# A change to a kernel

A Trainium2 kernel in raw Bass. Each change is traced through the code before it is run; then its result is given, and at the end why.

## The inputs

From the reference program:

~~~python
kernel_name = 'mk_xattn_ffn_d2_seqx_r4_7e9017'
~~~

The reference program's inputs, by name, type and shape:

~~~text
x: float32 [16, 512, 256]
ctx_1024: float32 [16, 64, 256]
mask_Bx1xSxS2_fk0: float32 [16, 1, 512, 64]
mask_Bx1xSxS2_ik1: int32 [16, 1, 512, 64]
L0_xattn_Wq: float32 [256, 256]
L0_xattn_bq: float32 [256]
L0_xattn_Wk: float32 [256, 256]
L0_xattn_bk: float32 [256]
L0_xattn_Wv: float32 [256, 256]
L0_xattn_bv: float32 [256]
L0_xattn_Wo: float32 [256, 256]
L0_xattn_bo: float32 [256]
L0_ffn_w_gate: float32 [768, 256]
L0_ffn_w_up: float32 [768, 256]
L0_ffn_w_down: float32 [256, 768]
L1_xattn_Wo: float32 [256, 256]
L1_xattn_bo: float32 [256]
L1_ffn_gate_w: float32 [16, 256]
L1_ffn_e_bias: float32 [16]
L1_ffn_gate_proj: float32 [16, 128, 256]
L1_ffn_up_proj: float32 [16, 128, 256]
L1_ffn_down_proj: float32 [16, 256, 128]
L1_ffn_shared_gate_w: float32 [128, 256]
L1_ffn_shared_up_w: float32 [128, 256]
L1_ffn_shared_down_w: float32 [256, 128]
~~~

## The kernel

This version passes the check below. Parts that the changes do not touch are left out, as marked.

~~~python
from contextlib import ExitStack
import concourse.bass as bass
from concourse import mybir
P = 128
F32, F16, BF16 = mybir.dt.float32, mybir.dt.float16, mybir.dt.bfloat16
I32, I16, U16 = mybir.dt.int32, mybir.dt.int16, mybir.dt.uint16
ALU, ACT, AX = mybir.AluOpType, mybir.ActivationFunctionType, mybir.AxisListType
RMAX = bass.bass_isa.ReduceOp.max
B, S, D = 16, 512, 256
KEYS, HEADS, HD = 64, 16, 16
NT = B * S // P
TPB = S // P
KC = D // P
HPP = P // HD
PAIRS = HEADS // 2
VC = HD + 1
# ... lines 17 to 19 left out
NE, INTER = 16, 128
GROUPS, PER_GROUP, TOPK_GROUP, TOP_K, SCALING = 4, 4, 2, 4, 2.5
WS = 64.0
QMAX = 32767.0
EPS = 1e-5
PASSES = ((0, 0), (0, 1), (1, 0))
def bc(ap, axis, n):
    a = ap.unsqueeze(axis)
    shape = list(a.shape)
    shape[axis] = n
    return a.to_broadcast(shape)
class Tiles:
    def __init__(self, count, unroll, lead, depth):
        self.count, self.unroll, self.lead, self.depth = count, unroll, lead, depth
    def run(self, eng, step):
        for n in range(self.lead):
            step(n // self.unroll, n % self.unroll, lambda lag, n=n: 0 <= n - lag < self.count)
        with eng.Fori(self.lead // self.unroll, self.count // self.unroll) as r:
            for j in range(self.unroll):
                step(r, j, lambda lag: True)
        for n in range(self.count, self.count + self.depth):
            step(n // self.unroll, n % self.unroll, lambda lag, n=n: 0 <= n - lag < self.count)
def since(value, least=1):
    return not isinstance(value, int) or value >= least
def wait(eng, sem, value):
    if since(value):
        eng.wait_ge(sem, value)
class Chain:
    def __init__(self, eng, sem):
        self.eng, self.sem, self.n = eng, sem, 0
# ... lines 50 to 53 left out
class Stage:
    cleared = []
    def __init__(self, nc, name):
        self.nc, self.name, self.ctx, self.sems = nc, name, ExitStack(), []
# ... lines 58 to 61 left out
        for sem in self.sems:
            self.nc.gpsimd.sem_clear(sem)
        for sem in Stage.cleared:
# ... lines 65 to 67 left out
    def sb(self, name, shape, dt):
        return self.ctx.enter_context(self.nc.sbuf_tensor(f"{self.name}_{name}", shape, dt))
    def sem(self, name):
        self.sems.append(self.nc.alloc_semaphore(f"{self.name}_{name}"))
        return self.sems[-1]
def constants(nc, g):
    with Stage(nc, "const") as st:
        zeroed = st.sem("zeroed")
        written = st.sem("written")
        with nc.Block() as block:
            @block.gpsimd
            def _(pool):
# ... lines 80 to 82 left out
                nc.gpsimd.affine_select(out=g.ident32[:, :], in_=g.ident32[:, :], compare_op=ALU.not_equal,
                                        fill=1.0, base=0, pattern=[[-1, P]], channel_multiplier=1).then_inc(written, 1)
                nc.gpsimd.affine_select(out=g.head_mask[:, :, :], in_=g.head_mask[:, :, :], compare_op=ALU.is_ge,
                                        fill=0.0, base=0, pattern=[[-HD, HPP], [0, KEYS]],
                                        channel_multiplier=1).then_inc(written, 1)
                pool.wait_ge(written, 2)
                nc.gpsimd.affine_select(out=g.head_mask[:, :, :], in_=g.head_mask[:, :, :], compare_op=ALU.is_ge,
                                        fill=0.0, base=HD - 1, pattern=[[HD, HPP], [0, KEYS]],
# ... lines 91 to 96 left out
def finish_stats(nc, eng, g, side, sems):
    steps, var_ready, std_ready, done = sems
    if side == "act":
        eng.wait_ge(var_ready, 1)
        nc.scalar.activation(g.rstd[:, :], g.var[:, :], ACT.Sqrt).then_inc(std_ready, 1)
        return
    chain = Chain(eng, steps)
    even_m, even_v = g.stats[:, :, 1], g.stats[:, :, 2]
    odd_m, odd_v = g.stats[:, :, 4], g.stats[:, :, 5]
    chain(nc.vector.tensor_tensor(g.mean[:, :], even_m, odd_m, ALU.add))
    chain(nc.vector.tensor_scalar(g.mean[:, :], g.mean[:, :], 0.5, None, ALU.mult))
    chain(nc.vector.tensor_tensor(g.var[:, :], even_m, odd_m, ALU.subtract))
    chain(nc.vector.tensor_tensor(g.var[:, :], g.var[:, :], g.var[:, :], ALU.mult))
    chain(nc.vector.tensor_scalar(g.var[:, :], g.var[:, :], 0.25, EPS, ALU.mult, ALU.add))
    chain(nc.vector.tensor_tensor(g.rstd[:, :], even_v, odd_v, ALU.add))
# ... lines 112 to 118 stand in the diff
        ctx_parts = st.sb("ctx_parts", [P, 2, KC, B * KEYS], F16)
        w_raw = st.sb("w_raw", [P, 4, KC, D], F32)
        loaded = {k: st.sem(f"loaded_{k}") for k in ("ctx", "w", "bias", "ctx_dup")}
        x_loaded = [st.sem(f"x_loaded{b}") for b in range(B if layer == 0 else 0)]
        split_hi, split_lo = st.sem("split_hi"), st.sem("split_lo")
        zeroed, ones_set = st.sem("zeroed"), st.sem("ones_set")
# ... lines 125 to 135 stand in the diff
            targets = [wq, wo, wkv[:, 0], wkv[:, 1]]
        else:
            ctx_dup = st.sb("ctx_dup", [P, B, D], F32)
            k_parts = ctx_parts
            names = ["L1_xattn_WoT"]
            targets = [wo]
        NW = len(names)
        with nc.Block() as block:
            @block.sync
            def _(sp):
# ... lines 146 to 155 stand in the diff
                        sp.dma_start(v_bias[KEYS * e:KEYS * (e + 1)],
                                     bv[e:e + 1].to_broadcast([KEYS, PAIRS, HD])).then_inc(loaded["bias"], 16)
                    for b in range(B):
                        sp.dma_start(g.res[:, TPB * b:TPB * (b + 1), :],
                                     io["x"][b].rearrange("(t p) d -> p t d", p=P)).then_inc(x_loaded[b], 16)
                else:
# ... lines 162 to 170 stand in the diff
                    col = e * VC + HD
                    nc.gpsimd.memset(vbd[KEYS * e:KEYS * (e + 1), :, :, col:col + 1], 1.0).then_inc(ones_set, 1)
            @block.scalar
            def _(act):
                act.wait_ge(loaded["ctx"], 16)
                nc.scalar.copy(ctx_parts[:, 0], ctx_t[:, :, :]).then_inc(split_hi, 1)
                for n in range(NW):
                    act.wait_ge(loaded["w"], 16 * NW)
                    nc.scalar.mul(targets[n][:, 0], w_raw[:, n], WS).then_inc(split_hi, 1)
                if layer == 0:
                    for h in range(KC):
# ... lines 182 to 188 stand in the diff
            @block.tensor
            def _(pe):
                if layer:
# ... lines 192 to 201 left out
                for b in range(B):
                    if b >= 4:
                        pe.wait_ge(v_stored, 2 * (b - 3))
                    for e in range(2):
                        for k in range(KC):
                            w = [wkv[:, 1, i, k, :].rearrange("c (p e d) -> c e p d", e=2, d=HD)[:, e] for i in range(2)]
                            for i, (a, m) in enumerate(PASSES):
                                last = nc.tensor.matmul(ps[KEYS * e:KEYS * (e + 1), 4 + b % 4, 0:PAIRS * HD],
                                                        ctx_parts[:, a, k, KEYS * b:KEYS * (b + 1)], w[m],
                                                        start=(k == 0 and i == 0), stop=(k == KC - 1 and i == 2))
# ... lines 212 to 217 stand in the diff
                    dve.wait_ge(split_hi, n + 2)
# ... lines 219 to 225 stand in the diff
                        raw = w_raw[:, n, :, :].rearrange("p k n -> p (k n)")
                        nc.vector.tensor_scalar(raw, ps[:, n], 1.0 / WS, key_bias[:, h:h + 1], ALU.mult, ALU.add).then_inc(k_lo, 1)
                        dve.wait_ge(k_lo, 2 * n + 1)
                        nc.vector.tensor_tensor(k_parts[:, 1, h, 512 * c:512 * (c + 1)], raw,
                                                k_parts[:, 0, h, 512 * c:512 * (c + 1)], ALU.subtract).then_inc(k_lo, 1)
# ... lines 231 to 238 left out
                if layer == 0:
                    for b in range(B):
                        dve.wait_ge(v_product, b + 1)
                        for e in range(2):
                            rows = slice(KEYS * e, KEYS * (e + 1))
                            nc.vector.scalar_tensor_tensor(
                                vbd[rows, b, :, VC * e:VC * e + HD],
                                ps[rows, 4 + b % 4, 0:PAIRS * HD].rearrange("p (a d) -> p a d", d=HD), 1.0 / WS,
                                v_bias[rows], ALU.mult, ALU.add).then_inc(v_stored, 1)
# ... lines 248 to 253 left out
                else:
                    dve.wait_ge(loaded["ctx_dup"], 32)
                    for e in range(2):
                        rows = slice(KEYS * e, KEYS * (e + 1))
                        nc.vector.tensor_copy(vbd[rows, :, :, VC * e:VC * e + HD],
# ... lines 259 to 267 stand in the diff
        probs = st.sb("probs", [P, 4, HEADS, KEYS], F32)
        probs_t = st.sb("probs_t", [P, 2, PAIRS, P], F32)
        row_max = st.sb("row_max", [P, 4, HEADS], F32)
        row_sum = st.sb("row_sum", [P, 2, HEADS], F32)
        heads_out = st.sb("heads_out", [P, 2, D], F32)
# ... lines 273 to 279 stand in the diff
            mask = st.sb("mask", [P, TPB, KEYS], I32)
# ... lines 281 to 289 stand in the diff
        ps_s = ps[:, 1:3, :].rearrange("p a (h k) -> p (a h) k", k=KEYS)
# ... lines 291 to 297 stand in the diff
                by_tile = io[f"mask{layer}"].rearrange("(t p) k -> t p k", p=P)
                for t in range(TPB):
# ... lines 300 to 306 stand in the diff
                        sp.dma_start(io["x1_spill"][:, c - 1], res[:, bass.ds((c - 1) * TPB, TPB), :]).then_inc(s["stored"], 16)
                if layer == 0:
                    sp.wait_ge(s["residual"], B * TPB)
                    sp.dma_start(io["x1_spill"][:, B - 1], res[:, (B - 1) * TPB:, :]).then_inc(s["stored"], 16)
                    sp.wait_ge(s["stored"], 16 * B)
            @block.gpsimd
# ... lines 313 to 343 stand in the diff
                                    last = nc.tensor.matmul(ps_q[:, m], wq[:, a, k, P * m:P * (m + 1)],
# ... lines 345 to 368 stand in the diff
                                                        start=(layer == 0 and i == 0), stop=(i == 2))
                        last.then_inc(s["scores"], 1)
# ... lines 371 to 489 stand in the diff
                        nc.vector.reciprocal(row_sum[:, slot], ps_v[:, :, HD]).then_inc(s["recip"], 1)
                        dve.wait_ge(s["recip"], u + 1)
# ... lines 492 to 501 stand in the diff
(M_H, M_G, M_U, M_V, M_O, S_H, INV_H, K_G, S_G, K_U, K_V, K_O, K_OUT, TMP, S_U, S_V) = range(16)
def col(g, c):
    return g.scal[:, c:c + 1]
# ... lines 505 to 510 left out
def ffn_prep(nc, g, io, w_gu, w_d, h_parts_t, scratch):
    NB = NI * D // QB
    WCOLS = NI * D
    with Stage(nc, "quant") as st:
        raw = scratch[:, 0:6 * WCOLS].bitcast(F32).rearrange("p (t n) -> p t n", t=3)
        ratio = scratch[:, 6 * WCOLS:8 * WCOLS].bitcast(F32)
        w_parts = scratch[:, 8 * WCOLS:10 * WCOLS].bitcast(F16).rearrange("p (a n) -> p a n", a=2)
        block_max = st.sb("block_max", [P, NB], F32)
# ... lines 519 to 531 stand in the diff
        with nc.Block() as block:
            @block.sync
            def _(sp):
                for n, name in enumerate(("w_gate", "w_up")):
                    sp.dma_start(raw[:, n].rearrange("p (i d) -> p i d", d=D),
                                 io[f"L0_ffn_{name}"].rearrange("(i p) d -> p i d", p=P)).then_inc(s["raw_loaded"], 16)
                sp.dma_start(raw[:, 2].rearrange("p (r i) -> p r i", r=KC),
                             io["L0_ffn_w_down"].rearrange("(r p) i -> p r i", p=P)).then_inc(s["raw_loaded"], 16)
                sp.wait_ge(s["raw_loaded"], 48)
            @block.gpsimd
            def _(pool):
                pool.wait_ge(s["row_peak"], 1)
                nc.gpsimd.partition_all_reduce(col(g, M_H), row_peak[:, :], P, RMAX).then_inc(s["all_peak"], 1)
# ... lines 545 to 556 stand in the diff
                    src = ps16[4 + n % 4][:, 0:FF]
                    part, q = (n % 4) // 2, n % 2
# ... lines 559 to 562 left out
                    nc.scalar.copy(dst, src).then_inc(s["w_stored"], 1)
                def step(r, j, live):
                    if live(0):
                        c = 2 * r + j
                        act.wait_ge(s["h_int"], c + 1)
                        wait(act, s["h_t"], c - 1)
                        nc.scalar.copy(h_split[:, j, 0], h_int[:, j]).then_inc(s["h_hi"], 1)
# ... lines 570 to 578 left out
            def _(pe):
# ... lines 580 to 592 left out
                def step(r, j, live):
                    if live(1):
                        c, slot = 2 * r + j - 1, (j - 1) % 2
                        pe.wait_ge(s["h_lo"], c + 1)
# ... lines 597 to 603 left out
                        last.then_inc(s["h_t"], 1)
                pipe.run(pe, step)
            @block.vector
            def _(dve):
# ... lines 608 to 615 stand in the diff
                    chain(nc.vector.tensor_reduce(block_max[:, :], blocks, AX.X, ALU.max, apply_absolute_value=True))
                    chain(nc.vector.tensor_scalar(block_step[:, :], block_max[:, :], 1.0 / 7.0, 1e-12, ALU.mult, ALU.max))
                    chain(nc.vector.reciprocal(block_inv[:, :], block_step[:, :]))
# ... lines 619 to 622 left out
                    if t:
                        dve.wait_ge(s["w_t"], 4 * t)
                    chain(nc.vector.tensor_scalar(w_parts[:, 0], ratio, WS, None, ALU.mult))
                    nc.vector.scalar_tensor_tensor(w_parts[:, 1], ratio, WS, w_parts[:, 0], ALU.mult,
                                                   ALU.subtract).then_inc(s["w_split"], 1)
# ... lines 628 to 644 left out
                        nc.vector.tensor_tensor(h_split[:, j, 1], h_int[:, j], h_split[:, j, 0], ALU.subtract).then_inc(s["h_lo"], 1)
# ... lines 646 to 653 left out
def ffn_peaks(nc, g, w_gu, h_parts_t):
    pipe = Tiles(NC, 1, 1, 0)
# ... lines 656 to 692 left out
def ffn_gate(nc, g, w_gu, h_parts_t, gate_int):
    pipe = Tiles(NC, 1, 1, 0)
# ... lines 695 to 720 left out
                        act.sem_inc(s["held"], 1)
# ... lines 722 to 753 left out
def ffn_up(nc, g, io, w_gu, h_parts_t, gate_int):
    pipe = Tiles(NC, 1, 1, 0)
    with Stage(nc, "up") as st:
# ... lines 757 to 761 left out
        stored = [st.sem(f"up_stored{n}") for n in range(PAIR_I)]
        s = {k: st.sem(k) for k in ("product", "up_int", "sig", "sig_int", "gate_int", "value", "peak", "row_peak",
                                    "all_peak", "steps")}
        with nc.Block() as block:
# ... lines 766 to 783 left out
            def _(act):
                def step(r, j, live):
                    for n in range(PAIR_I):
                        u = PAIR_I * r + n
                        wait(act, s["peak"], u - PAIR_I + 1)
                        nc.scalar.activation(sig[:, n], gate_int(n)[:, :, bass.ds(r * S, S)], ACT.Sigmoid,
                                             scale=col(g, S_G)).then_inc(s["sig"], 1)
# ... lines 791 to 793 left out
                        nc.scalar.activation(up_int[:, n], g.psum[:, 2 * n:2 * n + 2, :], ACT.Identity,
                                             scale=col(g, K_U)).then_inc(s["up_int"], 1)
# ... lines 796 to 827 left out
def ffn_down(nc, g, io, w_d, gate_int, res):
    pipe = Tiles(NC, 2, 2, 0)
    with Stage(nc, "down") as st:
        up_int = st.sb("up_int", [P, PAIR_I, 2, S], I16)
        o_int = st.sb("o_int", [P, PAIR_I, 2, S], I16)
        o_parts = st.sb("o_parts", [P, PAIR_I, 2, 2, S], F16)
# ... lines 834 to 877 left out
                    nc.vector.tensor_tensor(o_parts[:, n, 1], o_int[:, n], o_parts[:, n, 0], ALU.subtract).then_inc(s["o_lo"], 1)
# ... lines 879 to 904 left out
def moe_prep(nc, g, io, res, h_t):
    HT, LO = range(1, 3)
    NX = NE * NT
    pipe = Tiles(NT, 4, 8, LO)
    with Stage(nc, "route") as st:
        normed = st.sb("normed", [P, 4, D], F32)
# ... lines 911 to 913 left out
        scores = st.sb("scores", [P, NT, NE], F32)
# ... lines 915 to 923 left out
        sems = (st.sem("stat_steps"), st.sem("var_ready"), st.sem("std_ready"), st.sem("rstd_ready"))
        s = {k: st.sem(k) for k in ("loaded", "gate_hi", "gate_lo", "normed", "h_t", "h_hi", "h_lo", "logits",
                                    "logits_out", "scores", "steps")}
# ... lines 927 to 1032 left out
def moe(nc, g, io, res, h_t):
    WN = 2 * KC * INTER + D
    HALF = 2
    with Stage(nc, "moe") as st:
# ... lines 1037 to 1041 left out
        raw_loaded = [st.sem(f"raw_loaded{n}") for n in range(2)]
# ... lines 1043 to 1161 left out
def build(nc, io, upto=99):
    Stage.cleared = []
    with ExitStack() as ctx:
        def sb(name, shape, dt):
            return ctx.enter_context(nc.sbuf_tensor(name, shape, dt))
        g = Shared()
        g.psum = ctx.enter_context(nc.psum_tensor("psum", [P, 8, 512], F32))
        g.ident32 = sb("ident32", [P, P], F32)
        g.ident16 = sb("ident16", [P, P], F16)
        g.identb = sb("identb", [P, P], BF16)
        g.head_mask = sb("head_mask", [P, HPP, KEYS], F16)
        g.stats = sb("stats", [P, NT, 6], F32)
# ... lines 1174 to 1180 stand in the diff
        g.scal = sb("scal", [P, 16], F32)
        g.res = sb("res", [P, NT, D], F32)
        wide = sb("wide", [P, NT * 2 * KC * P], F16)
        constants(nc, g)
        wide_rows = wide[:, :].bitcast(F32).rearrange("p (t d) -> p t d", d=D)
        res_words = g.res[:, :, :].rearrange("p t d -> p (t d)")
        shape = dict(a=2, b=B, m=KC, h=HPP)
        def attend(layer, res, kbd):
            with nc.sbuf_tensor(f"values{layer}", [P, B, PAIRS, 2 * VC], F32) as vbd:
# ... lines 1190 to 1193 left out
        with Stage(nc, "ffn") as st:
# ... lines 1195 to 1199 left out
            with nc.sbuf_tensor("w_gu", [P, 2, 2, KC, FF], F16) as w_gu:
# ... lines 1201 to 1210 left out
        with nc.sbuf_tensor("expert_w", [P, NE + 1, NT], F32) as g.expert_w:
            h_t = res_words.bitcast(F16).rearrange("p (a k n) -> p a k n", a=2, k=KC)
            moe_prep(nc, g, io, wide_rows, h_t)
            moe(nc, g, io, wide_rows, h_t)
def dump(nc, io, rows):
    with nc.semaphore("dumped") as sem, nc.Block() as block:
# ... lines 1217 to 1242 left out
def program(nc, arrays, upto=99):
    io = {k: nc.dram_tensor(k, v.shape, mybir.dt.from_np(v.dtype), kind="ExternalInput").ap() for k, v in arrays.items()}
    io["x1_spill"] = nc.dram_tensor("x1_spill", (P, B, TPB, D), F32, kind="Internal").ap()
    io["up_spill"] = nc.dram_tensor("up_spill", (P, NC, PAIR_I, 2, S), I16, kind="Internal").ap()
    if upto != 99:
        io["dbg"] = nc.dram_tensor("dbg", (P, NT, D), F32, kind="ExternalOutput").ap()
    io["out"] = nc.dram_tensor("out", (B, S, D), F32, kind="ExternalOutput").ap()
# ... lines 1250 to 1256 left out
    return run(nc, [arrays], core_ids=[0]).results[0]["out"]
~~~

## The check

Each version is built for the chip and then run in the instruction-level simulator with its race detector on. The run must end, and the outputs must be finite and agree with the reference within bounds. A version can fail by a data race, a semaphore race, a deadlock, NaN or inf, wrong values, a read of memory that it has not written, or a refusal by the build. The simulator fills memory that was never written with NaN and refuses most reads of bytes that still belong to an earlier tile.

## Change 1, to the kernel above

~~~diff
--- before.py
+++ after.py
@@ -112,7 +112,8 @@
     chain(nc.vector.tensor_scalar(g.rstd[:, :], g.rstd[:, :], 1.0 / D, None, ALU.mult))
     nc.vector.tensor_tensor(g.var[:, :], g.var[:, :], g.rstd[:, :], ALU.add).then_inc(var_ready, 1)
     eng.wait_ge(std_ready, 1)
-    nc.vector.reciprocal(g.rstd[:, :], g.rstd[:, :]).then_inc(done, 1)
+    chain(nc.vector.reciprocal(g.rstd[:, :], g.rstd[:, :]))
+    nc.vector.scalar_tensor_tensor(g.shift[:, :], g.mean[:, :], -1.0, g.rstd[:, :], ALU.mult, ALU.mult).then_inc(done, 1)
 def attention_prep(nc, g, io, layer, kbd, vbd, wq, wo):
     with Stage(nc, f"prep{layer}") as st:
         ctx_t = st.sb("ctx_t", [P, KC, B * KEYS], F32)
@@ -125,11 +126,16 @@
         k_product, k_hi, k_lo = st.sem("k_product"), st.sem("k_hi"), st.sem("k_lo")
         v_product, v_stored = st.sem("v_product"), st.sem("v_stored")
         stats_done = st.sem("stats_done")
+        out_bias = st.sb("out_bias", [1, D], F32)
+        bias_low = st.sb("bias_low", [1, D], F16)
+        bias_loaded, bias_zeroed, bias_hi = st.sem("bias_loaded"), st.sem("bias_zeroed"), st.sem("bias_hi")
+        bias_lo, bias_placed = st.sem("bias_lo"), st.sem("bias_placed")
         sems = (st.sem("stat_steps"), st.sem("var_ready"), st.sem("std_ready"), st.sem("rstd_ready"))
         ps = g.psum
         if layer == 0:
             wkv = st.sb("wkv", [P, 2, 2, KC, D], F16)
             v_bias = st.sb("v_bias", [P, PAIRS, HD], F32)
+            q_bias_raw = st.sb("q_bias_raw", [P, KC], F32)
             key_bias = st.sb("key_bias", [P, KC], F32)
             k_parts = st.sb("k_parts", [P, 2, KC, B * KEYS], F16)
             names = ["L0_xattn_Wq", "L0_xattn_Wo", "L0_xattn_Wk", "L0_xattn_Wv"]
@@ -146,10 +152,11 @@
                 sp.dma_start(ctx_t[:, :, :], io["ctx_T"].rearrange("(k p) n -> p k n", p=P)).then_inc(loaded["ctx"], 16)
                 for n, name in enumerate(names):
                     sp.dma_start(w_raw[:, n], io[name].rearrange("(k p) n -> p k n", p=P)).then_inc(loaded["w"], 16)
-                bo = io[f"L{layer}_xattn_bo"].rearrange("(a n) -> a n", a=1)
-                sp.dma_start(g.out_bias[:, :], bo.to_broadcast([P, D])).then_inc(loaded["bias"], 16)
+                sp.dma_start(out_bias[:, :], io[f"L{layer}_xattn_bo"].rearrange("(a n) -> a n", a=1)).then_inc(bias_loaded, 16)
+                sp.wait_ge(bias_lo, 1)
+                sp.dma_start(g.bias_rows[1:2, :], bias_low[:, :]).then_inc(bias_placed, 16)
                 if layer == 0:
-                    sp.dma_start(g.q_bias[:, :], io["L0_xattn_bq"].rearrange("(k p) -> p k", p=P), allow_slow_non_contiguous=True).then_inc(loaded["bias"], 16)
+                    sp.dma_start(q_bias_raw[:, :], io["L0_xattn_bq"].rearrange("(k p) -> p k", p=P), allow_slow_non_contiguous=True).then_inc(loaded["bias"], 16)
                     sp.dma_start(key_bias[:, :], io["L0_xattn_bk"].rearrange("(k p) -> p k", p=P), allow_slow_non_contiguous=True).then_inc(loaded["bias"], 16)
                     bv = io["L0_xattn_bv"].rearrange("(p e d) -> e p d", e=2, d=HD)
                     for e in range(2):
@@ -162,9 +169,11 @@
                     for e in range(2):
                         sp.dma_start(ctx_dup[KEYS * e:KEYS * (e + 1)],
                                      io["ctx"].rearrange("b k d -> k b d")).then_inc(loaded["ctx_dup"], 16)
-                sp.wait_ge(loaded["bias"], 16 * (5 if layer == 0 else 1))
+                sp.wait_ge(bias_placed, 16)
             @block.gpsimd
             def _(pool):
+                nc.gpsimd.memset(g.ones_rows[:, :], 1.0)
+                nc.gpsimd.memset(g.bias_rows[:, :], 0.0).then_inc(bias_zeroed, 1)
                 nc.gpsimd.memset(vbd[:, :, :, :], 0.0).then_inc(zeroed, 1)
                 pool.wait_ge(zeroed, 1)
                 for e in range(2):
@@ -182,7 +191,7 @@
                         for c in range(2):
                             n = 2 * h + c
                             act.wait_ge(k_product, n + 1)
-                            act.wait_ge(loaded["bias"], 16 * 5)
+                            act.wait_ge(loaded["bias"], 16 * 4)
                             nc.scalar.activation(k_parts[:, 0, h, 512 * c:512 * (c + 1)], ps[:, n], ACT.Identity,
                                                  bias=key_bias[:, h:h + 1], scale=1.0 / WS).then_inc(k_hi, 1)
                 finish_stats(nc, act, g, "act", sems)
@@ -212,6 +221,15 @@
                     last.then_inc(v_product, 1)
             @block.vector
             def _(dve):
+                dve.wait_ge(bias_loaded, 16)
+                dve.wait_ge(bias_zeroed, 1)
+                nc.vector.tensor_scalar(g.bias_rows[0:1, :], out_bias[:, :], WS, None, ALU.mult).then_inc(bias_hi, 1)
+                dve.wait_ge(bias_hi, 1)
+                nc.vector.scalar_tensor_tensor(bias_low[:, :], out_bias[:, :], WS, g.bias_rows[0:1, :], ALU.mult,
+                                               ALU.subtract).then_inc(bias_lo, 1)
+                if layer == 0:
+                    dve.wait_ge(loaded["bias"], 16 * 4)
+                    nc.vector.tensor_scalar(g.q_bias[:, :], q_bias_raw[:, :], WS, None, ALU.mult)
                 dve.wait_ge(split_hi, 1)
                 nc.vector.tensor_tensor(ctx_parts[:, 1], ctx_t[:, :, :], ctx_parts[:, 0], ALU.subtract).then_inc(split_lo, 1)
                 for n in range(NW):
@@ -219,7 +237,7 @@
                     nc.vector.scalar_tensor_tensor(targets[n][:, 1], w_raw[:, n], WS, targets[n][:, 0],
                                                    ALU.mult, ALU.subtract).then_inc(split_lo, 1)
                 if layer == 0:
-                    dve.wait_ge(loaded["bias"], 16 * 5)
+                    dve.wait_ge(loaded["bias"], 16 * 4)
                     for n in range(2 * KC):
                         h, c = n // 2, n % 2
                         dve.wait_ge(k_hi, n + 1)
@@ -259,9 +277,8 @@
                                               ctx_dup[rows].rearrange("p b (a e d) -> p b e a d", e=2, d=HD)[:, :, e])
                 finish_stats(nc, dve, g, "dve", sems)
 def attention(nc, g, io, layer, res, kbd, vbd, wq, wo):
-    LN, HT, QP, SC, SM, PT, AV, OT, OUT = range(9)
-    EX = SM
-    pipe = Tiles(NT, 4, 12, OUT)
+    LN, HT, QP, SC, MX, EX, PT, AV, OT, OUT, RES = range(11)
+    pipe = Tiles(NT, TPB, 12, RES)
     with Stage(nc, f"attn{layer}") as st:
         normed = st.sb("normed", [P, 2, D], F32)
         h_parts = st.sb("h_parts", [P, 4, 2, KC, P], F16)
@@ -273,7 +290,6 @@
         o_parts = st.sb("o_parts", [P, 2, 2, KC, P], F16)
         if layer == 0:
             q_parts = st.sb("q_parts", [P, 2, 2, KC, P], F16)
-            q_f32 = st.sb("q_f32", [P, KC, P], F32)
             fill = st.sb("fill", [P, HEADS, KEYS], F32)
             mask = st.sb("mask", [P, TPB, KEYS], F32)
         else:
@@ -281,9 +297,9 @@
             mask_fill = st.sb("mask_fill", [P, TPB, KEYS], BF16)
         mask_loaded = [st.sem(f"mask_loaded{t}") for t in range(TPB)]
         s = {k: st.sem(k) for k in (
-            "fill_ready", "normed", "h_t", "h_hi", "h_lo", "q", "q_hi", "q_f32", "q_lo", "scores",
-            "masked", "fill", "filled", "max", "shifted", "exp", "p_t", "p_t_out", "av", "recip", "heads", "o_t",
-            "o_hi", "o_lo", "projected", "bias", "residual", "stored")}
+            "normed", "h_t", "h_hi", "h_lo", "q", "q_hi", "q_lo", "scores", "mask_used", "fill", "filled", "max",
+            "shifted", "exp", "p_t", "p_t_out", "av", "recip", "heads", "o_t", "o_hi", "o_lo", "projected",
+            "residual", "stored", "held")}
         ps = g.psum
         ps_h = ps[:, 0, 0:D].rearrange("p (k n) -> p k n", k=KC)
         ps_q = ps[:, 7, 0:D].rearrange("p (k n) -> p k n", k=KC)
@@ -291,7 +307,8 @@
         ps_p = ps[:, 3:5, :].rearrange("p a (r q) -> p (a r) q", q=P)
         ps_v = ps[:, 5, 0:PAIRS * 2 * VC].rearrange("p (h c) -> p h c", c=VC)
         ps_o = ps[:, 6, 0:D].rearrange("p (k n) -> p k n", k=KC)
-        ps_y = ps[:, 6, D:2 * D]
+        ps_y = ps[:, 6, D:2 * D] if layer == 0 else ps[:, 7, 0:D]
+        exp_scale = 0.25 / WS if layer == 0 else 1.0 / 16.0
         with nc.Block() as block:
             @block.sync
             def _(sp):
@@ -300,7 +317,7 @@
                     sp.dma_start(mask[:, t], by_tile[t]).then_inc(mask_loaded[t], 16)
                 with sp.Fori(1, B) as c:
                     for t in range(TPB):
-                        sp.wait_ge(s["masked" if layer == 0 else "fill_ready"], (c - 1) * TPB + t + 1)
+                        sp.wait_ge(s["mask_used" if layer == 0 else "fill"], (c - 1) * TPB + t + 1)
                         sp.dma_start(mask[:, t], by_tile[c * TPB + t]).then_inc(mask_loaded[t], 16)
                     if layer == 0:
                         sp.wait_ge(s["residual"], c * TPB)
@@ -313,31 +330,32 @@
             def _(pool):
                 def step(r, j, live):
                     n = TPB * r + j
-                    if live(HT):
-                        u = n - HT
-                        pool.wait_ge(s["normed"], u + 1)
-                        nc.gpsimd.tensor_tensor(res[:, u, :], res[:, u, :], g.out_bias[:, :], ALU.add).then_inc(s["bias"], 1)
-                    if layer == 0 and live(SM):
-                        u, slot = n - SM, (j - SM) % 4
+                    if live(MX):
+                        u, slot = n - MX, (j - MX) % 4
                         pool.wait_ge(s["max"], u + 1)
                         nc.gpsimd.tensor_tensor(probs[:, slot], probs[:, slot], bc(row_max[:, slot], 2, KEYS),
                                                 ALU.subtract).then_inc(s["shifted"], 1)
-                pipe.run(pool, step)
+                    if live(SC):
+                        u, slot = n - SC, (j - SC) % 4
+                        pool.wait_ge(s["fill"], u + 1)
+                        nc.gpsimd.tensor_tensor(probs[:, slot], probs[:, slot], fill[:, :, :], ALU.add).then_inc(s["filled"], 1)
+                if layer == 0:
+                    pipe.run(pool, step)
             @block.tensor
             def _(pe):
                 def step(r, j, live):
                     n = TPB * r + j
                     if live(HT):
-                        u = n - HT
+                        u, slot = n - HT, (j - HT) % 2
                         pe.wait_ge(s["normed"], u + 1)
                         wait(pe, s["h_lo"], u)
                         for k in range(KC):
-                            last = nc.tensor.transpose(ps_h[:, k], normed[:, (j - HT) % 2, P * k:P * (k + 1)], g.ident32[:, :])
+                            last = nc.tensor.transpose(ps_h[:, k], normed[:, slot, P * k:P * (k + 1)], g.ident32[:, :])
                         last.then_inc(s["h_t"], 1)
                     if layer == 0 and live(QP):
                         u = n - QP
                         pe.wait_ge(s["h_lo"], u + 1)
-                        wait(pe, s["q_f32"], u)
+                        wait(pe, s["q_lo"], u)
                         for m in range(KC):
                             for k in range(KC):
                                 for i, (a, b) in enumerate(PASSES):
@@ -345,24 +363,25 @@
                                                             h_parts[:, (j - QP) % 4, b, k], start=(k == 0 and i == 0),
                                                             stop=(k == KC - 1 and i == 2))
                         last.then_inc(s["q"], 1)
-                    if live(OUT):
-                        u = n - OUT
-                        pe.wait_ge(s["o_lo"], u + 1)
+                    if live(OT):
+                        u, slot = n - OT, (j - OT) % 2
+                        pe.wait_ge(s["heads"], u + 1)
+                        wait(pe, s["o_lo"], u)
+                        if layer == 0:
+                            wait(pe, s["residual"], u - 1)
                         for k in range(KC):
-                            for i, (a, b) in enumerate(PASSES):
-                                last = nc.tensor.matmul(ps_y, o_parts[:, (j - OUT) % 2, a, k], wo[:, b, k],
-                                                        start=(k == 0 and i == 0), stop=(k == KC - 1 and i == 2))
-                        last.then_inc(s["projected"], 1)
+                            last = nc.tensor.transpose(ps_o[:, k], heads_out[:, slot, P * k:P * (k + 1)], g.ident32[:, :])
+                        last.then_inc(s["o_t"], 1)
                     if live(SC):
                         u = n - SC
                         batch = r + (j - SC) // TPB
                         pe.wait_ge(s["q_lo" if layer == 0 else "h_lo"], u + 1)
-                        wait(pe, s["masked" if layer == 0 else "shifted"], u)
+                        wait(pe, s["mask_used" if layer == 0 else "shifted"], u)
                         q = q_parts[:, (j - SC) % 2] if layer == 0 else h_parts[:, (j - SC) % 4]
                         for m in range(KC):
                             out = ps[:, 1 + m, :]
                             if layer == 1:
-                                pe.wait_ge(s["fill_ready"], u + 1)
+                                pe.wait_ge(s["fill"], u + 1)
                                 nc.tensor.matmul(out, g.identb[:, :], bc(mask_fill[:, (j - SC) % 4], 1, HPP), start=True, stop=False)
                             for i, (a, b) in enumerate(PASSES):
                                 last = nc.tensor.matmul(out, q[:, a, m], kbd[:, b, batch, m],
@@ -371,119 +390,128 @@
                     if live(PT):
                         u, slot = n - PT, (j - PT) % 4
                         pe.wait_ge(s["exp"], u + 1)
-                        wait(pe, s["p_t_out"], u)
-                        for a in range(PAIRS):
-                            pair = probs[:, slot, 2 * a:2 * a + 2, :].rearrange("p h k -> p (h k)")
-                            last = nc.tensor.transpose(ps_p[:, a], pair, g.ident32[:, :])
-                        last.then_inc(s["p_t"], 1)
+                        for half in range(2):
+                            wait(pe, s["p_t_out"], 2 * u + half - 1)
+                            for a in range(PAIRS // 2 * half, PAIRS // 2 * (half + 1)):
+                                pair = probs[:, slot, 2 * a:2 * a + 2, :].rearrange("p h k -> p (h k)")
+                                last = nc.tensor.transpose(ps_p[:, a], pair, g.ident32[:, :])
+                            last.then_inc(s["p_t"], 1)
                     if live(AV):
-                        u = n - AV
+                        u, slot = n - AV, (j - AV) % 2
                         batch = r + (j - AV) // TPB
-                        pe.wait_ge(s["p_t_out"], u + 1)
+                        pe.wait_ge(s["p_t_out"], 2 * u + 2)
                         wait(pe, s["heads"], u)
                         for a in range(PAIRS):
                             last = nc.tensor.matmul(ps_v[:, 2 * a:2 * a + 2, :].rearrange("p h c -> p (h c)"),
-                                                    probs_t[:, (j - AV) % 2, a], vbd[:, batch, a], start=True, stop=True)
+                                                    probs_t[:, slot, a], vbd[:, batch, a], start=True, stop=True)
                         last.then_inc(s["av"], 1)
-                    if live(OT):
-                        u = n - OT
-                        pe.wait_ge(s["heads"], u + 1)
-                        wait(pe, s["residual"], u)
+                    if live(OUT):
+                        u, slot = n - OUT, (j - OUT) % 2
+                        pe.wait_ge(s["o_lo"], u + 2 if layer == 0 and live(OT) else u + 1)
+                        if layer == 1:
+                            wait(pe, s["residual"], u)
+                        nc.tensor.matmul(ps_y, g.ones_rows[:, :], g.bias_rows[:, :], start=True, stop=False)
                         for k in range(KC):
-                            last = nc.tensor.transpose(ps_o[:, k], heads_out[:, (j - OT) % 2, P * k:P * (k + 1)], g.ident32[:, :])
-                        last.then_inc(s["o_t"], 1)
+                            for i, (a, b) in enumerate(PASSES):
+                                last = nc.tensor.matmul(ps_y, o_parts[:, slot, a, k], wo[:, b, k],
+                                                        start=False, stop=(k == KC - 1 and i == 2))
+                        last.then_inc(s["projected"], 1)
                 pipe.run(pe, step)
             @block.scalar
             def _(act):
                 def step(r, j, live):
                     n = TPB * r + j
                     if live(HT):
-                        u = n - HT
+                        u, slot = n - HT, (j - HT) % 4
                         act.wait_ge(s["h_t"], u + 1)
                         wait(act, s["q" if layer == 0 else "scores"], u - 3)
-                        nc.scalar.copy(h_parts[:, (j - HT) % 4, 0], ps_h[:, :, :]).then_inc(s["h_hi"], 1)
+                        nc.scalar.copy(h_parts[:, slot, 0], ps_h[:, :, :]).then_inc(s["h_hi"], 1)
                     if layer == 0 and live(QP):
-                        u = n - QP
-                        act.wait_ge(s["q_f32"], u + 1)
+                        u, slot = n - QP, (j - QP) % 2
+                        act.wait_ge(s["q"], u + 1)
                         wait(act, s["scores"], u - 1)
-                        nc.scalar.copy(q_parts[:, (j - QP) % 2, 0], q_f32[:, :, :]).then_inc(s["q_hi"], 1)
+                        for m in range(KC):
+                            last = nc.scalar.activation(q_parts[:, slot, 0, m], ps_q[:, m], ACT.Identity, bias=g.q_bias[:, m:m + 1])
+                        last.then_inc(s["q_hi"], 1)
+                    if live(OT):
+                        u, slot = n - OT, (j - OT) % 2
+                        act.wait_ge(s["o_t"], u + 1)
+                        wait(act, s["projected"], u - 1)
+                        nc.scalar.copy(o_parts[:, slot, 0], ps_o[:, :, :]).then_inc(s["o_hi"], 1)
                     if live(EX):
                         u, slot = n - EX, (j - EX) % 4
                         act.wait_ge(s["shifted"], u + 1)
-                        nc.scalar.activation(probs[:, slot], probs[:, slot], ACT.Exp,
-                                             scale=0.25 if layer == 0 else 1.0 / 16.0).then_inc(s["exp"], 1)
+                        nc.scalar.activation(probs[:, slot], probs[:, slot], ACT.Exp, scale=exp_scale).then_inc(s["exp"], 1)
+                    if live(LN):
+                        u, slot = n, j % 2
+                        wait(act, s["h_t"], u - 1)
+                        if since(u - 1):
+                            act.sem_inc(s["held"], 1)
+                        nc.scalar.activation(normed[:, slot], res[:, u, :], ACT.Identity, bias=g.shift[:, bass.ds(u, 1)],
+                                             scale=g.rstd[:, bass.ds(u, 1)]).then_inc(s["normed"], 1)
                     if live(PT):
-                        u = n - PT
-                        act.wait_ge(s["p_t"], u + 1)
+                        u, slot = n - PT, (j - PT) % 2
                         wait(act, s["av"], u - 1)
-                        nc.scalar.copy(probs_t[:, (j - PT) % 2], ps_p[:, :, :]).then_inc(s["p_t_out"], 1)
-                    if live(OT):
-                        u = n - OT
-                        act.wait_ge(s["o_t"], u + 1)
-                        wait(act, s["projected"], u - 1)
-                        nc.scalar.copy(o_parts[:, (j - OT) % 2, 0], ps_o[:, :, :]).then_inc(s["o_hi"], 1)
+                        for half in range(2):
+                            pairs = slice(PAIRS // 2 * half, PAIRS // 2 * (half + 1))
+                            act.wait_ge(s["p_t"], 2 * u + half + 1)
+                            nc.scalar.copy(probs_t[:, slot, pairs], ps_p[:, pairs]).then_inc(s["p_t_out"], 1)
                 pipe.run(act, step)
             @block.vector
             def _(dve):
                 def step(r, j, live):
                     n = TPB * r + j
-                    if live(LN):
-                        u = n
-                        wait(dve, s["h_t"], u - 1)
-                        nc.vector.tensor_scalar(normed[:, j % 2], res[:, u, :], g.mean[:, bass.ds(u, 1)], g.rstd[:, bass.ds(u, 1)],
-                                                ALU.subtract, ALU.mult).then_inc(s["normed"], 1)
+                    if live(RES):
+                        u = n - RES
+                        dve.wait_ge(s["projected"], u + 1)
+                        nc.vector.scalar_tensor_tensor(res[:, u, :], ps_y, 1.0 / WS, res[:, u, :], ALU.mult,
+                                                       ALU.add).then_inc(s["residual"], 1)
+                    if layer == 0 and live(MX):
+                        u, slot = n - MX, (j - MX) % 4
+                        dve.wait_ge(s["filled"], u + 1)
+                        nc.vector.tensor_reduce(row_max[:, slot], probs[:, slot], AX.X, ALU.max).then_inc(s["max"], 1)
                     if layer == 1 and live(LN):
                         u, slot = n, j % 4
                         dve.wait_ge(mask_loaded[slot], 16 * r + 16)
                         wait(dve, s["scores"], u - 3)
                         nc.vector.tensor_scalar(mask_fill[:, slot], mask[:, slot], 0.0, -1e20, ALU.is_equal,
-                                                ALU.mult).then_inc(s["fill_ready"], 1)
+                                                ALU.mult).then_inc(s["fill"], 1)
                     if live(HT):
                         u, slot = n - HT, (j - HT) % 4
                         dve.wait_ge(s["h_hi"], u + 1)
                         nc.vector.tensor_tensor(h_parts[:, slot, 1], ps_h[:, :, :], h_parts[:, slot, 0], ALU.subtract).then_inc(s["h_lo"], 1)
                     if layer == 0 and live(QP):
-                        u = n - QP
-                        dve.wait_ge(s["q"], u + 1)
-                        wait(dve, s["q_lo"], u)
+                        u, slot = n - QP, (j - QP) % 2
+                        dve.wait_ge(s["q_hi"], u + 1)
                         for m in range(KC):
-                            last = nc.vector.tensor_scalar(q_f32[:, m], ps_q[:, m], 1.0 / WS, g.q_bias[:, m:m + 1],
-                                                           ALU.mult, ALU.add)
-                        last.then_inc(s["q_f32"], 1)
-                    if live(OUT):
-                        u = n - OUT
-                        dve.wait_ge(s["projected"], u + 1)
-                        dve.wait_ge(s["bias"], u + 1)
-                        nc.vector.scalar_tensor_tensor(res[:, u, :], ps_y, 1.0 / WS, res[:, u, :], ALU.mult,
-                                                       ALU.add).then_inc(s["residual"], 1)
+                            last = nc.vector.scalar_tensor_tensor(q_parts[:, slot, 1, m], ps_q[:, m], g.q_bias[:, m:m + 1],
+                                                                  q_parts[:, slot, 0, m], ALU.add, ALU.subtract)
+                        last.then_inc(s["q_lo"], 1)
+                    if live(OT):
+                        u, slot = n - OT, (j - OT) % 2
+                        dve.wait_ge(s["o_hi"], u + 1)
+                        nc.vector.tensor_tensor(o_parts[:, slot, 1], ps_o[:, :, :], o_parts[:, slot, 0], ALU.subtract).then_inc(s["o_lo"], 1)
+                    if live(RES):
+                        u = n - RES
                         dve.wait_ge(s["residual"], u + 1)
                         nc.vector.bn_stats(g.stats[:, u, :], res[:, u, :])
                     if live(SC):
                         u, slot = n - SC, (j - SC) % 4
                         dve.wait_ge(s["scores"], u + 1)
-                        wait(dve, s["p_t"], u - 3)
+                        wait(dve, s["p_t"], 2 * (u - 3))
+                        t = probs[:, slot]
                         if layer == 0:
                             batch = r + (j - SC) // TPB
                             dve.wait_ge(mask_loaded[slot], 16 * batch + 16)
-                            t = probs[:, slot]
-                            nc.vector.tensor_tensor(t, ps_s[:, :, :], bc(mask[:, slot], 1, HEADS), ALU.mult).then_inc(s["masked"], 1)
-                            dve.wait_ge(s["masked"], u + 1)
+                            nc.vector.tensor_tensor(t, ps_s[:, :, :], bc(mask[:, slot], 1, HEADS), ALU.mult).then_inc(s["mask_used"], 1)
+                            dve.wait_ge(s["mask_used"], u + 1)
                             wait(dve, s["filled"], u)
-                            nc.vector.tensor_scalar(fill[:, :, :], t, 0.0, -4e9, ALU.is_equal, ALU.mult).then_inc(s["fill"], 1)
-                            dve.wait_ge(s["fill"], u + 1)
-                            nc.vector.tensor_tensor(t, t, fill[:, :, :], ALU.add).then_inc(s["filled"], 1)
-                            dve.wait_ge(s["filled"], u + 1)
-                            nc.vector.tensor_reduce(row_max[:, slot], t, AX.X, ALU.max).then_inc(s["max"], 1)
+                            nc.vector.tensor_scalar(fill[:, :, :], t, 0.0, -1e9 / exp_scale, ALU.is_equal, ALU.mult).then_inc(s["fill"], 1)
                         else:
                             nc.vector.tensor_reduce(row_max[:, slot], ps_s[:, :, :], AX.X, ALU.max).then_inc(s["max"], 1)
                             dve.wait_ge(s["max"], u + 1)
-                            nc.vector.tensor_tensor(probs[:, slot], ps_s[:, :, :], bc(row_max[:, slot], 2, KEYS),
+                            nc.vector.tensor_tensor(t, ps_s[:, :, :], bc(row_max[:, slot], 2, KEYS),
                                                     ALU.subtract).then_inc(s["shifted"], 1)
-                    if layer == 0 and live(QP):
-                        u = n - QP
-                        dve.wait_ge(s["q_hi"], u + 1)
-                        nc.vector.tensor_tensor(q_parts[:, (j - QP) % 2, 1], q_f32[:, :, :], q_parts[:, (j - QP) % 2, 0],
-                                                ALU.subtract).then_inc(s["q_lo"], 1)
                     if live(AV):
                         u, slot = n - AV, (j - AV) % 2
                         dve.wait_ge(s["av"], u + 1)
@@ -492,10 +520,6 @@
                         wait(dve, s["o_t"], u - 1)
                         nc.vector.tensor_tensor(heads_out[:, slot].rearrange("p (h d) -> p h d", d=HD), ps_v[:, :, 0:HD],
                                                 bc(row_sum[:, slot], 2, HD), ALU.mult).then_inc(s["heads"], 1)
-                    if live(OT):
-                        u, slot = n - OT, (j - OT) % 2
-                        dve.wait_ge(s["o_hi"], u + 1)
-                        nc.vector.tensor_tensor(o_parts[:, slot, 1], ps_o[:, :, :], o_parts[:, slot, 0], ALU.subtract).then_inc(s["o_lo"], 1)
                 pipe.run(dve, step)
 NC = B
 PAIR_I = NI // 2
@@ -519,13 +543,12 @@
         block_step = st.sb("block_step", [P, NB], F32)
         block_inv = st.sb("block_inv", [P, NB], F32)
         w_int = st.sb("w_int", [P, WCOLS], I16)
-        shift = st.sb("shift", [P, NT], F32)
         peaks = st.sb("peaks", [P, NC], F32)
         row_peak = st.sb("row_peak", [P, 1], F32)
         h_int = st.sb("h_int", [P, 2, TPB, D], I16)
         h_split = st.sb("h_split", [P, 2, 2, TPB, D], F16)
         sems = (st.sem("stat_steps"), st.sem("var_ready"), st.sem("std_ready"), st.sem("rstd_ready"))
-        s = {k: st.sem(k) for k in ("raw_loaded", "steps", "w_split", "w_t", "w_stored", "shift", "applied",
+        s = {k: st.sem(k) for k in ("raw_loaded", "steps", "w_split", "w_t", "w_stored", "applied",
                                     "peak", "row_peak", "all_peak", "h_int", "h_hi", "h_lo", "h_t", "h_stored")}
         pipe = Tiles(NC, 2, 2, 1)
         ps16 = [g.psum[:, b, :].bitcast(F16) for b in range(8)]
@@ -545,12 +568,12 @@
             @block.scalar
             def _(act):
                 finish_stats(nc, act, g, "act", sems)
-                act.wait_ge(s["shift"], 1)
+                act.wait_ge(sems[3], 1)
                 with act.Fori(0, NC) as c:
                     for t in range(TPB):
                         u = c * TPB + t
                         last = nc.scalar.activation(g.res[:, u, :], g.res[:, u, :], ACT.Identity,
-                                                    bias=shift[:, bass.ds(u, 1)], scale=g.rstd[:, bass.ds(u, 1)])
+                                                    bias=g.shift[:, bass.ds(u, 1)], scale=g.rstd[:, bass.ds(u, 1)])
                     last.then_inc(s["applied"], 1)
                 for n in range(12):
                     act.wait_ge(s["w_t"], n + 1)
@@ -608,8 +631,6 @@
                 finish_stats(nc, dve, g, "dve", sems)
                 dve.wait_ge(sems[3], 1)
                 chain = Chain(dve, s["steps"])
-                chain(nc.vector.scalar_tensor_tensor(shift[:, :], g.mean[:, :], -1.0, g.rstd[:, :], ALU.mult, ALU.mult))
-                dve.sem_inc(s["shift"], 1)
                 dve.wait_ge(s["raw_loaded"], 48)
                 for t in range(3):
                     blocks = raw[:, t].rearrange("p (b q) -> p b q", q=QB)
@@ -1174,7 +1195,9 @@
         g.mean = sb("mean", [P, NT], F32)
         g.var = sb("var", [P, NT], F32)
         g.rstd = sb("rstd", [P, NT], F32)
-        g.out_bias = sb("out_bias", [P, D], F32)
+        g.shift = sb("shift", [P, NT], F32)
+        g.ones_rows = sb("ones_rows", [32, P], F16)
+        g.bias_rows = sb("bias_rows", [32, D], F16)
         g.q_bias = sb("q_bias", [P, KC], F32)
         wq = sb("wq", [P, 2, KC, D], F16)
         wo = sb("wo", [P, 2, KC, D], F16)
~~~

### Trace

1. Hunks in order.
- `finish_stats`: the reciprocal goes through `chain`, then `g.shift = -mean*rstd` increments `done`.
- `attention_prep`: `out_bias` and `bias_low` staging, five bias semaphores, `q_bias_raw`. `g.bias_rows` row 0 (DVE) and row 1 (DMA), memsets of `g.ones_rows` and `g.bias_rows`. The `loaded["bias"]` count drops from 5 to 4.
- `attention`: eleven stages, depth `RES`=10. `q_f32` is removed, `masked` becomes `mask_used`, `fill_ready` becomes `fill`, and `held` is new.
- PSUM: `ps_y` is in bank 6 columns 256..511 for layer 0 and bank 7 for layer 1. `ps_p` is used in halves, banks 3 and 4.
- Pool: bias add removed; MX subtract and fill add. PE: OT moves early and OUT late. ACT: LN, q bias, half copies. DVE: RES at the top.
- `ffn_prep`: the local `shift` goes. `build`: new shared tiles.

2. Prep semaphores. SP loads ctx, weights and `out_bias`, then `sp.wait_ge(bias_lo, 1)`. DVE begins with `bias_loaded` 16 and `bias_zeroed` 1. Pool increments the latter with no prior wait, so no cycle forms. DVE writes row 0, waits `bias_hi`, writes `bias_low` and increments `bias_lo`; the DMA then fills row 1 and SP waits `bias_placed` 16. Layer 0 also issues q, key and two v-bias loads: 4 × 16 = 64, which matches `16 * 4`. Row 1's DMA follows the memset through `bias_lo`, which follows `bias_zeroed`. Legal and ordered.

3. Bias product. `ones_rows` [32,128] against `bias_rows` [32,256] gives [128,256] in one bank. Rows 2..31 are zero, so the result is WS·bias, and RES multiplies by 1/WS. Both operands are fp16 in SBUF from partition 0. The later matmuls use `start=False`, so they add to it. Values are right.

4. Scale of q. `q_bias` is WS times raw, and `ps_q` holds WS·q, so q_parts carry 64·q. `exp_scale = 0.25 / WS` undoes that, and the fill constant is divided by the same scale. Consistent.

5. Could the new stage order deadlock? Take step n=20 of layer 0.
- PE HT (19) needs `normed` from ACT LN at step 19.
- PE OT (12) needs `heads` 13 from DVE AV at step 19, `o_lo` 12, and `residual` 11. Tile 10's residual is DVE RES at step 20, the first item there, needing `projected` 11 from PE step 19.
- PE OUT (11) needs `o_lo` 13, from DVE OT (12) at step 20, which needs `o_hi` from ACT.
- DVE MX (16) needs `filled` 17 from Pool SC at step 19. Pool MX (16) comes after DVE MX at step 20. ACT EX (15) needs `shifted` 16 from Pool step 19.
Every wait points backward or to an earlier item of the same step. No cycle.

6. Half copies. PE half 0 of tile u waits `p_t_out` 2u-1, so the previous tile's half 0 has left bank 3; half 1 waits 2u, so bank 4 is free. ACT waits `p_t` 2u+half+1. AV waits 2u+2. Probs slot reuse waits `p_t` 2(u-3), meaning tiles through u-4 are transposed. These agree.

7. Is bank 6 safe in layer 0, where `ps_o` and `ps_y` share it? Steady state, n=20: OT (12) waits `residual` u-1 = 11, so DVE has read `ps_y` for tiles 0..10 and the latest projected tile, 10, is out. It then writes `ps_o`. OUT (11) waits `o_lo` u+2 = 13, so ACT and DVE are done with `ps_o` of tile 12. It then writes `ps_y`, whose former content, tile 10, was covered by the OT wait. So the protection of `ps_y` against its own previous reader sits inside `if live(OT)`, not in the OUT block.

8. Does that protection hold in the tail? The tail runs n=64..73. At n=71: OT is live with u=63 and waits `residual` 62 (tiles 0..61 read). OUT u=62 waits `o_lo` 64, writes `ps_y`, and raises `projected` to 63.
At n=72: lag 8 gives 64, so `live(OT)` is false. Lag 9 gives 63, so OUT is live. Its wait is `s["o_lo"], u + 2 if layer == 0 and live(OT) else u + 1` = 64, already met at n=71. The line `if layer == 1: wait(pe, s["residual"], u)` does nothing in layer 0. No other PE stage is live: HT 71, QP 70, SC 69, PT 66, AV 65 are all past 63.
So PE issues `nc.tensor.matmul(ps_y, g.ones_rows[:, :], g.bias_rows[:, :], start=True, stop=False)` for tile 63 right behind tile 62's last matmul.

9. Who reads tile 62? DVE at n=72, RES u=62: `dve.wait_ge(s["projected"], u + 1)` = 63, then `scalar_tensor_tensor(res[:, u, :], ps_y, ...)`. Nothing makes PE wait for it: `o_lo` 64 was incremented by DVE at step 71, before this read. So tile 63's write and tile 62's read of the same bytes of bank 6 are unordered on every schedule. The Trainium skill's PSUM page says a TensorE write against a VectorE read of one bank and quadrant raises a collision and that software must guard it by semaphore.

10. Does layer 1 share the fault? There OUT waits `residual` u = 63 before tile 63, so tile 62 is read first. Only layer 0 is exposed.

11. Remaining places. ACT LN reads `res` tile u, which DVE RES writes ten steps later; `normed` reuse waits `h_t` u-1, clearing tile u-2. `held` is only incremented, and no printed line waits on it. `ffn_prep` waits `sems[3]` before reading `g.shift`, whose writer carries that increment. `q_bias` and `ones_rows` have no increment of their own and are read in a later block; the block-end code is the builder's and is not printed.

12. Weighing: prep, values, stage order and steady state hold. The one fault is the last layer 0 projection, which overwrites `ps_y` with no wait on the residual of tile 62. It is present on every schedule and is met before layer 1. The overwrite could also spoil tile 62's values, but the unordered pair comes first for a race detector. Forecast: a data race on PSUM bank 6 between PE and DVE.

Verdict before the run: it fails with a data race (chance of passing: 4 in 100).

### Result

The version deadlocked.

~~~text
DeadlockException: Deadlock detected!
simulate(): machine quiescent with 7 timeline(s) still parked — deadlock:
  Core 0: SP waits for DVE, DVE waits for SP.
  The program has branches, so an instruction said to be still to come may never run.
  Core 0: SP is stuck at I-10509 (FusedRegOps, just before kernel.py:324): attn0_residual (Sem168) is 2 and must be >= 4. DVE I-2537 (TensorScalarPtr, kernel.py:467) would add 1, but comes 10 instructions after I-2510, where DVE is stuck; 13 more instructions would add to it.
  Core 0: DVE is stuck at I-2510 (TensorTensor, kernel.py:506): attn0_mask_loaded0 (Sem141) is 32 and must be >= 48. SP I-648 (DMACopy, kernel.py:321) adds 16 on each pass of its loop, and SP is stuck in that loop at I-10509.
  Core 0: ACT is stuck at I-2116 (RegisterAlu, just before kernel.py:440): attn0_o_t (Sem164) is 4 and must be >= 5. PE I-1227 (Matmult, kernel.py:373) would add 1, but comes 3 instructions after I-1221, where PE is stuck; 11 more instructions would add to it.
  Core 0: PE is stuck at I-1221 (RegisterAlu, just before kernel.py:373): attn0_heads (Sem163) is 4 and must be >= 5. DVE I-2518 (TensorTensor, kernel.py:521) would add 1, but comes 5 instructions after I-2510, where DVE is stuck; 11 more instructions would add to it.
  Core 0: PL is stuck at I-731 (TensorTensor, kernel.py:341): attn0_fill (Sem154) is 8 and must be >= 9. DVE I-2513 (TensorScalarPtr, kernel.py:509) would add 1, but comes 2 instructions after I-2510, where DVE is stuck; 7 more instructions would add to it.
~~~

## Trying a fix

The message names a ring between SP and DVE that step 5 left out by not following SP. In its first pass (c=1), SP reloads all four mask slots, then waits `residual` >= 4. Tile 3's residual needs DVE step 13, because `RES` is 10. At step 11 DVE has finished residuals 0 and 1, hence 2, and its SC for tile 8 needs `mask_loaded0` >= 48, which is SP's pass c=2. The old `OUT` was 8, so tile 3's residual came at step 11 ahead of SC. The new `RES` stage set it off. ACT, PE and Pool starve behind DVE. Mask reloads must not wait for residuals, so the spills get their own loop, sooner than shortening the pipeline. Steps 8 and 9 hold too: tile 63's write of `ps_y` needs an unconditional residual wait.

~~~diff
--- before.py
+++ after.py
@@ -320,8 +320,8 @@
                         sp.wait_ge(s["mask_used" if layer == 0 else "fill"], (c - 1) * TPB + t + 1)
                         sp.dma_start(mask[:, t], by_tile[c * TPB + t]).then_inc(mask_loaded[t], 16)
-                    if layer == 0:
+                if layer == 0:
+                    with sp.Fori(1, B) as c:
                         sp.wait_ge(s["residual"], c * TPB)
                         sp.dma_start(io["x1_spill"][:, c - 1], res[:, bass.ds((c - 1) * TPB, TPB), :]).then_inc(s["stored"], 16)
-                if layer == 0:
                     sp.wait_ge(s["residual"], B * TPB)
                     sp.dma_start(io["x1_spill"][:, B - 1], res[:, (B - 1) * TPB:, :]).then_inc(s["stored"], 16)
@@ -409,6 +409,5 @@
                         u, slot = n - OUT, (j - OUT) % 2
                         pe.wait_ge(s["o_lo"], u + 2 if layer == 0 and live(OT) else u + 1)
-                        if layer == 1:
-                            wait(pe, s["residual"], u)
+                        wait(pe, s["residual"], u)
                         nc.tensor.matmul(ps_y, g.ones_rows[:, :], g.bias_rows[:, :], start=True, stop=False)
                         for k in range(KC):
~~~

Mask reloads now depend only on `mask_used`, so DVE always gets its mask. No attention stage rewrites a finished `res` tile, so later spills store the same rows, and `stored` still reaches 16 * B. The PE wait repeats OT's count while OT is live and adds only `residual` 63 before tile 63, which DVE supplies from `projected` 63. The remaining risk is a fault in layer 1 or a left-out part that the deadlock hid; the printed orders look sound. Chance of passing: 87 in 100.

The patched version passed the check.

The pass confirms that the ring between SP and DVE is gone. The patched version was not run on a chip. The new loop cures the deadlock and gives up an overlap: the spills of batches 0 to 14 now start only after the last mask reload is issued, where spills lagging a few batches would keep it. The PE wait closes the tail race by the code, but no run tested that hunk alone.

## Why change 1 failed

Where one engine runs both stages in order, a loop that waits for a late stage before it feeds an early one works only if that wait is met before the early stage runs dry. This follows from the code's semaphore counts; the old lag just fitted them.

The second rule: a write must be ordered after the last read of the bytes it replaces, in PSUM as elsewhere, at every step, the tail included.

A chip would hang too (not run): the waits form a cycle in the program itself, and the Trainium skill's page on debugging hangs lists an unsatisfiable set of semaphore waits among the causes.

The trace in hindsight. Step 5 went wrong. It concluded "Every wait points backward or to an earlier item of the same step. No cycle." after following PE, ACT, DVE and Pool at n=20, and never SP. It assumed the masks would arrive. Step 1 noted the rename to `mask_used` but not the unchanged `sp.wait_ge(s["residual"], c * TPB)`, printed in the diff. In general, residual 4c comes at step 4c+9, while the masks of batch c+1 are needed at 4c+7. Running n=11 by hand, with SP followed beside DVE, would have shown this.

Steps 7 to 9 recount correctly: tile 63's projection in layer 0 had no printed wait on tile 62's read of `ps_y`. The first run stopped before that place, so no run shows this second fault. The patched version lacks it, since PE now waits `residual` 63 there in both layers. Step 12 carried step 5's error on: it said that stage order and steady state hold and called this "The one fault", but the deadlock is another, and it comes first.

To carry over. When a change lengthens a software pipeline, recount any loop on another queue that waits on a late stage's semaphore before issuing loads for an early stage. Compare the step at which that count is reached with the step at which the next load is needed.
